# Graph message passing, then a normalised top-2 mixture-of-experts feed-forward layer

A Trainium2 kernel in raw Bass, and a series of changes to it. Each change is traced through the code, then its result is given.

Vector, Scalar and Tensor engines normalise `x` and store projected rows to `features`, while edges are sorted in blocks of 20 columns into per-tile pages through one-hot matrices, `M` and PSUM. The sync engine then loads the pages into `rec`, GpSimd gathers feature rows, and the Tensor engine sums them per tile for the residual, the norms and the router scores. Three parts of the tokens are routed in turn: GpSimd scatters tokens into `expert_in`, the expert feed-forward runs in groups of 256 rows, and answers go to `expert_out`, from which `fetch` gathers them for `final`. Most working buffers are two carvings of one region `U`, and rings are used in two halves. Order between engines and DMA queues comes only from counted semaphores.

## The inputs

The reference program's inputs, by name, type and shape:

~~~text
x: float32 [12500, 256]
src: int32 [212500]
dst: int32 [212500]
edge_weight: float32 [212500]
L0_gnn_W: float32 [256, 256]
L0_gnn_b: float32 [256]
L0_ffn_gamma: float32 [256]
L0_ffn_beta: float32 [256]
L0_ffn_Wr: float32 [256, 8]
L0_ffn_br: float32 [8]
L0_ffn_W1: float32 [8, 256, 512]
L0_ffn_b1: float32 [8, 512]
L0_ffn_W2: float32 [8, 512, 256]
L0_ffn_b2: float32 [8, 256]
~~~

## The kernel

This version passes the check below. Parts that the changes do not touch are left out, as marked.

~~~python
import concourse.bass as bass
from concourse import mybir
from contextlib import ExitStack
f32 = mybir.dt.float32
bf16 = mybir.dt.bfloat16
i32 = mybir.dt.int32
ALU = mybir.AluOpType
ACT = mybir.ActivationFunctionType
AX = mybir.AxisListType
class Steps:
    def __init__(self, engine, semaphore):
        self.engine, self.semaphore = engine, semaphore
        self.before, self.base, self.n = 0, 0, 0
    def __call__(self, instruction, held=None):
        self.n += 1
        instruction.then_inc(self.semaphore, 1)
        self.engine.wait_ge(self.semaphore, self.base + self.n)
        if held is not None:
            self.engine.sem_inc(held, 1)
    def enter(self, i, first, per_round):
        self.before, self.base, self.n, self.per_round = self.before + self.n, 0, 0, per_round
        self.base = (i - first) * per_round + self.before
    def leave(self, rounds):
        assert self.n == self.per_round, (self.n, self.per_round)
        self.before, self.base, self.n = self.before + rounds * self.per_round, 0, 0
        self.base = self.before
        self.before = self.before
    def straight(self):
        self.base = self.before
def ceil_div(a, b):
    return -(-a // b)
def _prod(shape):
    n = 1
    for s in shape:
        n *= s
    return n
def carve(region, parts):
    at, views = 0, []
    for shape, dt in parts:
        words = ceil_div(int(mybir.dt.size(dt)) * _prod(shape), 4)
        v = region[:, at:at + words]
        if dt != f32:
            v = v.bitcast(dt)
        v = v[:, 0:_prod(shape)]
        if len(shape) == 2:
            v = v.rearrange("p (a b) -> p a b", a=shape[0])
        if len(shape) == 3:
            v = v.rearrange("p (a b c) -> p a b c", a=shape[0], b=shape[1])
        views.append(v)
        at += words
    assert at <= region.shape[1], (at, region.shape)
    return views
def gnn_moe(nc, x, src, dst, edge_weight, gnn_W, gnn_b, gamma, beta, Wr, br, W1, b1_cols, W2, b2, out):
    P = 128
    N, D = x.shape
    E_EDGES = src.shape[0]
    NE, _, H = W1.shape
    KD, KH = D // P, H // P
    EPS = 1e-5
    TILES = ceil_div(N, P)
    PAIRS = TILES // 2
    LAST = N - (TILES - 1) * P
    R0, T0 = 125, 4
    ROUNDS0 = N // (R0 * T0)
    COLS = E_EDGES // P
    TAIL = E_EDGES - COLS * P
    BC = 20
    BLOCKS = ceil_div(COLS + 1, BC)
    EC = (BLOCKS + 1) * BC
    assert BLOCKS % 2 == 0 and 0 < TAIL < P
    NOBUCKET = 127
    W_ = BC + 2
    SL = 64
    CPT = 19
    CAP = CPT * P
    PAGES = CAP // SL
    PACK = 1 << 14
    GT = 256
    PARTS = [(0, 14), (14, 34), (34, PAIRS)]
    def groups_of(a, b):
        real = 2 * (min(b * 2 * P, N) - a * 2 * P)
        return (real + NE * (GT - 1)) // GT
    LATER = 3
    FFN_STEPS = [(PARTS[0][1] + LATER, PARTS[1][1] + 1, 2), (PARTS[1][1] + LATER, PAIRS, 4)]
    NG = [(b - a) * m for a, b, m in FFN_STEPS] + [ceil_div(groups_of(*PARTS[2]), 2) * 2]
# ... lines 86 to 89 left out
    GROUPS = sum(NG)
    SLOTS = GROUPS * GT
    MAXT = max(2 * (b - a) for a, b in PARTS)
    ctx = ExitStack()
    with ctx:
        def sb(name, shape, dt=f32):
            return ctx.enter_context(nc.sbuf_tensor(name, shape, dt))
        def sem(name):
            return ctx.enter_context(nc.semaphore(name))
        def sem2(name):
            return [sem(f"{name}{s}") for s in range(2)]
        features = nc.dram_tensor("features", [N + 1, D], f32, kind="Internal").ap()
        pages = nc.dram_tensor("pages", [TILES * PAGES, SL * 2], f32, kind="Internal").ap()
        tokens = nc.dram_tensor("tokens", [TILES * P, D], f32, kind="Internal").ap()
        residual = nc.dram_tensor("residual", [TILES * P, D], f32, kind="Internal").ap()
        expert_in = nc.dram_tensor("expert_in", [SLOTS, D], f32, kind="Internal").ap()
        expert_out = nc.dram_tensor("expert_out", [SLOTS, D], f32, kind="Internal").ap()
# ... lines 107 to 117 left out
        logits = sb("logits", [P, TILES, NE])
        slot = sb("slot", [P, TILES, 2], i32)
        gate = sb("gate", [P, 2, TILES])
        small0 = sb("small0", [P, 64])
        small = sb("small", [P, 64])
        ARENA = 42800
        U = sb("U", [P, ARENA])
        ps = ctx.enter_context(nc.psum_tensor("ps", [P, 8, 512], f32))
        (xin, xn0, xT0, hw_sb, src_raw, dst_raw, w_raw, fields, hi, bucket_no, oh_a, oh_b, reset, cum, prod,
         ohf_a, ohf_b, M_a, M_b, at_a, at_b) = carve(U, [
            ((T0, D), f32), ((T0, D), f32), ((T0 * KD, R0), f32), ((T0, D), f32),
            ((COLS + 1,), i32), ((COLS + 1,), i32), ((COLS + 1,), f32), ((EC, 2), f32), ((EC,), bf16),
            ((TILES, BC), bf16), ((TILES, W_), bf16), ((TILES, W_), bf16), ((TILES * W_,), bf16), ((TILES, W_), bf16),
            ((TILES, BC), bf16), ((TILES, BC), f32), ((TILES, BC), f32), ((BC, 2 * SL + 1), f32), ((BC, 2 * SL + 1), f32),
            ((BC, SL), f32), ((BC, SL), f32)])
        xin, xn0, hw_sb = xin[0:R0, :, :], xn0[0:R0, :, :], hw_sb[0:R0, :, :]
        oh, ohf, M, at_slot = (oh_a, oh_b), (ohf_a, ohf_b), (M_a, M_b), (at_a, at_b)
        seen = sb("seen", [P, TILES], i32)
        wrap = sb("wrap", [P, BC])
        slot_of = sb("slot_of", [P, BC])
        edge_f = [sb(f"edge_f{s}", [P, BC, 2]) for s in range(2)]
        lists = [sb(f"lists{s}", [P, 2 * SL + 1]) for s in range(2)]
        page = [sb(f"page{s}", [P, 2 * SL]) for s in range(2)]
        page_row = [sb(f"page_row{s}", [P, 1], i32) for s in range(2)]
        part_page, here, late, kept = (sb("part_page", [P, 2 * SL]), sb("here", [P, SL]), sb("late", [P, 2 * SL]),
                                       sb("kept", [P, 2 * SL]))
        st = sb("st", [P, 8])
        (rec, row_word, src_row, row_f, gathered, onehot_w, xpair, norm, tok, tokT, W1g, W2g, b2g, b1g, xs, xT, hT, ysb,
         tok_ring, y_ring, out_ring) = carve(U, [
            ((TILES * CPT, 2), f32), ((TILES * CPT,), i32), ((TILES * CPT,), i32), ((TILES * CPT,), f32),
            ((2 * CPT, D), f32), ((2 * CPT, P), f32), ((4, D), f32), ((2, D), f32), ((4, D), f32), ((2 * KD, P), f32),
# ... lines 149 to 153 left out
        KM = 2 * MAXT
# ... lines 155 to 162 left out
        AGG, TOKT, LOGIT, XT, HB, YB = 0, 2, 3, 4, 5, 7
# ... lines 164 to 182 left out
        s_out = sem("s_out")
        def hold(engine, semaphore, value):
            engine.wait_ge(semaphore, value)
            engine.sem_inc(s_held, 1)
        x_rounds = x.rearrange("(t p) d -> p t d", p=R0)
# ... lines 188 to 193 left out
        in_rows = expert_in.rearrange("(g p) d -> p g d", p=P)
        out_rows = expert_out.rearrange("(g p) d -> p g d", p=P)
        W1_e = W1.rearrange("e (k p) h -> p (e k) h", p=P)
        W2_e = W2.rearrange("e (k p) d -> p (e k) d", p=P)
        RUNS = [(0, 1, 0, 0, None), (1, PARTS[0][1] + 1, 0, 0, 0), (PARTS[0][1] + 1, FFN_STEPS[0][0], 0, 0, None),
                (FFN_STEPS[0][0], FFN_STEPS[0][0] + 1, 2, 0, None),
                (FFN_STEPS[0][0] + 1, FFN_STEPS[0][1], 2, 2, 1), (FFN_STEPS[0][1], FFN_STEPS[1][0], 0, 0, None),
                (FFN_STEPS[1][0], PAIRS - 1, 4, G0[1], None), (PAIRS - 1, PAIRS, 4, G0[1] + 4 * (PAIRS - 1 - FFN_STEPS[1][0]), None)]
        MIXED = PARTS[1][1] // 2
        def run_steps(engine, body, routed=None, own=None, per_step=None, begin=None):
            for a, b, m, g0, part in RUNS:
                if begin is not None:
                    begin(a)
                if b - a == 1:
                    body(a, [g0 + k for k in range(m)])
                elif b > a:
                    with engine.Fori(a, b) as p:
                        if own is not None:
                            own.enter(p, a, per_step)
                        body(p, [(p - a) * m + g0 + k for k in range(m)])
                    if own is not None:
                        own.leave(b - a)
                if part is not None and routed is not None:
                    routed(part)
        def is_first(p):
            return isinstance(p, int) and p == 0
        def is_last(p):
            return isinstance(p, int) and p == PAIRS - 1
        block = ctx.enter_context(nc.Block())
        @block.sync
        def _(sp):
# ... lines 225 to 234 left out
            for q in range(PAGES // 2):
                rows_q = TILES * 2
                sp.dma_start(pages[q * rows_q:q * rows_q + 112, :], zeros[0:112, 0:2 * SL]).then_inc(s_cleared, 16)
                sp.dma_start(pages[q * rows_q + 112:(q + 1) * rows_q, :], zeros[0:rows_q - 112, 0:2 * SL]).then_inc(s_cleared, 16)
            sp.dma_start(features[0:1, :], zeros[0:1, :]).then_inc(s_cleared, 16)
            def load_round0(i, first):
                if not first:
                    sp.wait_ge(s_xn0, i)
                sp.dma_start(xin, x_rounds[:, bass.ds(i * T0, T0), :]).then_inc(s_xin, 16)
            load_round0(0, True)
            with sp.Fori(1, ROUNDS0) as i:
                load_round0(i, False)
            with sp.Fori(0, GROUPS // 2) as i:
                sp.dma_start(in_rows[:, bass.ds(i * 4, 4), :],
                             zeros[:, None, :].broadcast_to([P, 4, D])).then_inc(s_exp_zero, 16)
            for s in range(2):
                sp.wait_ge(s_page_st[s], 16 * (BLOCKS // 2 + (s == 0)))
            sp.wait_ge(s_hw_st, 16 * ROUNDS0)
            TQ = TILES // 2
            for q in range(2):
                sp.dma_start(rec.rearrange("p (t c) f -> p t (c f)", t=TILES)[:, q * TQ:(q + 1) * TQ, :],
                             page_words[:, q * TQ:(q + 1) * TQ, :]).then_inc(s_rec_ld, 16)
            def load_up(g, h):
                e = sp.value_load(group_ids[0:1, bass.ds(g, 1)], min_val=0, max_val=NE - 1)
                if not (isinstance(g, int) and g < 2):
                    hold(sp, s_h, (g - 1) * KH)
                sp.dma_start(xs[:, 2 * h:2 * h + 2, :], in_rows[:, bass.ds(g * 2, 2), :]).then_inc(s_ld1[h], 16)
                sp.dma_start(W1g[:, KD * h:KD * h + KD, :], W1_e[:, bass.ds(e * KD, KD), :]).then_inc(s_ld1[h], 16)
                sp.dma_start(b1g[:, h, :], b1_cols[bass.ds(e, 1), :, :].rearrange("a p k -> p (a k)")).then_inc(s_ld1[h], 16)
            def load_down(g, h):
                e = sp.value_load(group_ids[0:1, bass.ds(g, 1)], min_val=0, max_val=NE - 1)
                if not (isinstance(g, int) and g < 2):
                    hold(sp, s_y, g - 1)
                sp.dma_start(W2g[:, KH * h:KH * h + KH, :], W2_e[:, bass.ds(e * KH, KH), :]).then_inc(s_ld2[h], 16)
                sp.dma_start(b2g[:, h:h + 1, :], b2[bass.ds(e, 1), :].partition_broadcast(P)).then_inc(s_ld2[h], 16)
            def store_pair(p, first):
                sp.wait_ge(s_tok, p + 1)
                sp.dma_start(res_tiles[:, bass.ds(p * 2, 2), :], xpair[:, 0:2, :]).then_inc(s_res_st[0], 16)
                sp.dma_start(tok_tiles[:, bass.ds(p * 2, 2), :], tok[:, 0:2, :]).then_inc(s_tok_st[0], 16)
            def sp_step(p, groups):
                m = len(groups)
                for k, g in enumerate(groups[:m // 2]):
# ... lines 277 to 285 left out
                if m == 2:
                    load_down(groups[1], 1)
            def sp_step_all(p, groups):
                sp_step(p, groups)
                if not is_first(p):
                    store_pair(p - 1, False)
                if not is_first(p):
                    sp.wait_ge(s_res_st[0], p * 16)
                load_x_single(p)
            def load_x_single(p):
                if is_last(p):
                    sp.dma_start(xpair[:, 0, :], x[(TILES - 2) * P:(TILES - 1) * P, :]).then_inc(s_x_ld[0], 16)
                    sp.dma_start(xpair[0:LAST, 1, :], x[(TILES - 1) * P:N, :]).then_inc(s_x_ld[0], 16)
                else:
                    sp.dma_start(xpair[:, 0:2, :], x_tiles[:, bass.ds(p * 2, 2), :]).then_inc(s_x_ld[0], 16)
            def load_dispatch(j, h, first):
                if not first:
                    sp.wait_ge(s_sent[h], (j - h) * 32)
                sp.dma_start(tok_ring[:, 2 * h:2 * h + 2, :], tok_tiles[:, bass.ds(j * 2, 2), :]).then_inc(s_tok_ld[h], 16)
                sp.dma_start(slot_st[h][:, :, :], slot[:, bass.ds(j * 2, 2), :]).then_inc(s_tok_ld[h], 16)
            def dispatch(part):
                a, b = PARTS[part]
                sp.wait_ge(s_routed, part + 1)
                sp.wait_ge(s_tok_st[0], b * 16)
                n = (b - a) // 2
                if a == 0:
                    load_dispatch(0, 0, True)
                    load_dispatch(1, 1, True)
                with sp.Fori(1 if a == 0 else 0, n) as i:
                    load_dispatch(i * 2 + a, 0, False)
                    load_dispatch(i * 2 + (a + 1), 1, False)
                if (b - a) % 2:
                    load_dispatch(b - 1, 0, False)
            def tokens_sent(p):
                for part in range(2):
                    if p == FFN_STEPS[part][0]:
                        for s in range(2):
                            sp.wait_ge(s_sent[s], 64 * PARTS[part][1] // 2)
            run_steps(sp, sp_step_all, dispatch, begin=tokens_sent)
            store_pair(PAIRS - 1, False)
            dispatch(2)
            def load_final(j, h, first):
                if not first:
                    hold(sp, s_out, j - 1)
                    sp.wait_ge(s_out_st[h], (j - h) * 8)
                sp.dma_start(out_ring[:, 2 * h:2 * h + 2, :], res_tiles[:, bass.ds(j * 2, 2), :]).then_inc(s_fetch_ld[h], 16)
                sp.dma_start(slot_st[h][:, :, :], slot[:, bass.ds(j * 2, 2), :]).then_inc(s_fetch_ld[h], 16)
            def store_final(j, h):
                sp.wait_ge(s_out, j + 1)
                sp.dma_start(out_tiles[:, bass.ds(j * 2, 2), :], out_ring[:, 2 * h:2 * h + 2, :]).then_inc(s_out_st[h], 16)
            for s in range(2):
                sp.wait_ge(s_sent[s], 64 * (ceil_div(PAIRS, 2) if s == 0 else PAIRS // 2))
            g2 = G0[2]
            load_up(g2, 0)
            load_down(g2, 0)
# ... lines 341 to 369 left out
            store_final(PAIRS - 2, 1)
            sp.wait_ge(s_out, PAIRS)
            sp.dma_start(out[(TILES - 2) * P:(TILES - 1) * P, :], out_ring[:, 0, :]).then_inc(s_out_st[0], 16)
            sp.dma_start(out[(TILES - 1) * P:N, :], out_ring[0:LAST, 1, :]).then_inc(s_out_st[0], 16)
            sp.wait_ge(s_out_st[0], 16 * (PAIRS // 2 + 2))
            sp.wait_ge(s_out_st[1], 16 * (PAIRS // 2))
        @block.gpsimd
        def _(pool):
# ... lines 378 to 390 left out
            for s in range(2):
                q.memset(M[s][:, :, 2 * SL:2 * SL + 1], 1.0)
            own(q.affine_select(out=lower[:, :], in_=ones[:, :], compare_op=ALU.is_gt, fill=0.0,
                                base=0, pattern=[[1, P]], channel_multiplier=-1))
            pool.sem_inc(s_pool_const, 1)
            def weights(k, s, first):
                hold(pool, s_slot_of, k + 1)
                if not first:
                    hold(pool, s_main, k - 1)
                q.tensor_tensor(M[s][:, :, 1:2 * SL:2], at_slot[s], edge_f[s][:, :, 1:2].broadcast_to([P, BC, SL]),
                                ALU.mult).then_inc(s_m2, 1)
            T = TILES
            def list_pages(k, s, first):
                hold(pool, s_lists, k + 1)
                if not first:
                    hold(pool, s_page_st[s], (k - s) * 8)
                ls = lists[s][0:T, :]
                pairs = ls[:, 0:2 * SL].rearrange("p (a f) -> p a f", f=2)
                fill, filled, full, still, number = (st[0:T, j:j + 1] for j in range(5))
                q.tensor_scalar(here[0:T, :], iota_row[0:T, 0:SL], fill, None, ALU.is_ge)
                own(q.tensor_tensor(filled, fill, ls[:, 2 * SL:2 * SL + 1], ALU.add), s_held)
                q.tensor_scalar(full, filled, float(SL), None, ALU.is_ge)
                q.tensor_scalar(still, filled, float(SL), None, ALU.is_lt)
                own(q.tensor_tensor(part_page[0:T, :].rearrange("p (a f) -> p a f", f=2), pairs,
                                    here[0:T, :, None].broadcast_to([T, SL, 2]), ALU.mult), s_held)
                q.tensor_copy(page_row[s][0:T, :], number)
                q.tensor_tensor(late[0:T, :], ls[:, 0:2 * SL], part_page[0:T, :], ALU.subtract)
                own(q.tensor_tensor(page[s][0:T, :], kept[0:T, :], part_page[0:T, :], ALU.add), s_held)
                if not (first and s == 0):
                    hold(pool, s_page_st[1 - s], (k + s) * 8 if s == 0 else (k + 1) * 8)
                q.indirect_dma_start(out=pages[:, :], out_offset=bass.IndirectOffsetOnAxis(ap=page_row[s][0:T, 0:1], axis=0),
                                     in_=page[s][0:T, :], in_offset=None, compute_op=ALU.bypass).then_inc(s_page_st[s], 16)
                q.tensor_tensor(number, number, full, ALU.add)
                own(q.tensor_scalar(kept[0:T, :], page[s][0:T, :], still, None, ALU.mult), s_held)
                q.tensor_scalar(full, full, -float(SL), None, ALU.mult)
                own(q.tensor_tensor(kept[0:T, :], kept[0:T, :], late[0:T, :], ALU.add), s_held)
                q.tensor_scalar(number, number, page_last[0:T, :], None, ALU.min)
                own(q.tensor_tensor(fill, filled, full, ALU.add), s_held)
                pool.sem_inc(s_listed, 1)
            SP_ = 6
# ... lines 431 to 445 left out
            list_pages(BLOCKS - 1, 1, False)
            pool.wait_ge(s_page_st[0], 16 * (BLOCKS // 2))
            pool.wait_ge(s_page_st[1], 16 * (BLOCKS // 2))
            own(q.tensor_copy(page_row[0][0:T, :], st[0:T, 4:5]))
            q.indirect_dma_start(out=pages[:, :], out_offset=bass.IndirectOffsetOnAxis(ap=page_row[0][0:T, 0:1], axis=0),
                                 in_=kept[0:T, :], in_offset=None, compute_op=ALU.bypass).then_inc(s_page_st[0], 16)
            pool.wait_ge(s_hw_st, 16 * ROUNDS0)
            def gather_tile(p, s):
                if not is_first(p):
                    hold(pool, s_agg, p * 2 + (s - 1))
                hold(pool, s_staged, p * 2 + (s + 1))
                for c in range(CPT):
                    q.indirect_dma_start(
                        out=gathered[:, s * CPT + c, :], out_offset=None, in_=features[:, :],
                        in_offset=bass.IndirectOffsetOnAxis(ap=idx[s][:, c:c + 1], axis=0),
                        compute_op=ALU.bypass).then_inc(s_gathered[s], 16)
            def gather_pair(p):
                gather_tile(p, 0)
                gather_tile(p, 1)
            def send(j, h, last):
                hold(pool, s_tok_ld[h], (j + (2 - h)) * 16)
                for t in range(2):
                    parts = LAST if last and t == 1 else P
                    for k in range(2):
                        q.indirect_dma_start(
                            out=expert_in[:, :],
                            out_offset=bass.IndirectOffsetOnAxis(ap=slot_st[h][0:parts, t, k:k + 1], axis=0),
                            in_=tok_ring[0:parts, 2 * h + t, :], in_offset=None,
                            compute_op=ALU.bypass).then_inc(s_sent[h], 16)
            def send_part(part):
                a, b = PARTS[part]
                with pool.Fori(0, (b - a) // 2) as i:
                    send(i * 2 + a, 0, False)
                    send(i * 2 + (a + 1), 1, False)
                if (b - a) % 2:
                    send(b - 1, 0, b == PAIRS)
            def gather_run(a, b):
                if a == 0:
                    gather_pair(0)
                    a = 1
                with pool.Fori(a, b) as p:
                    gather_pair(p)
            gather_run(0, PARTS[0][1] + 2)
            pool.wait_ge(s_exp_zero, 16 * (GROUPS // 2))
            send_part(0)
            gather_run(PARTS[0][1] + 2, PARTS[1][1] + 2)
            send_part(1)
            gather_run(PARTS[1][1] + 2, PAIRS)
            send_part(2)
            def fetch(j, h, first, last, answers):
                if not first:
                    hold(pool, s_out, j - 1)
                hold(pool, s_fetch_ld[h], (j + (2 - h)) * 16)
                for t in range(2):
                    parts = LAST if last and t == 1 else P
                    for k in range(2):
                        q.indirect_dma_start(
                            out=y_ring[0:parts, 4 * h + 2 * t + k, :], out_offset=None, in_=answers,
                            in_offset=bass.IndirectOffsetOnAxis(ap=slot_st[h][0:parts, t, k:k + 1], axis=0),
                            compute_op=ALU.bypass).then_inc(s_fetched[h], 16)
            for s in range(2):
                pool.wait_ge(s_y_st[s], 16 * (G0[2] // 2))
            earlier = expert_out[0:G0[2] * GT, :]
            fetch(0, 0, True, False, earlier)
            fetch(1, 1, True, False, earlier)
            with pool.Fori(1, MIXED) as i:
                fetch(i * 2, 0, False, False, earlier)
                fetch(i * 2 + 1, 1, False, False, earlier)
            for s in range(2):
                pool.wait_ge(s_y_st[s], 16 * (GROUPS // 2))
            with pool.Fori(MIXED, PAIRS // 2) as i:
                fetch(i * 2, 0, False, False, expert_out[:, :])
                fetch(i * 2 + 1, 1, False, False, expert_out[:, :])
            fetch(PAIRS - 1, 0, False, True, expert_out[:, :])
        @block.vector
        def _(dve):
            v = nc.vector
            step = Steps(dve, s_dve)
            v.memset(src_raw[:, COLS:COLS + 1], NOBUCKET * P)
            v.memset(dst_raw[:, COLS:COLS + 1], 0)
            v.memset(zeros[:, :], 0.0)
            v.memset(eps[:, :], EPS)
            v.memset(w_raw[:, COLS:COLS + 1], 0.0).then_inc(s_zero, 1)
# ... lines 529 to 551 left out
            def buckets(k, s, first):
                if not first:
                    dve.wait_ge(s_ohf, k - 1)
                v.tensor_tensor(oh[s][:, :, 2:W_], hi[:, None, bass.ds(k * BC, BC)].broadcast_to([P, TILES, BC]),
                                bucket_no, ALU.is_equal).then_inc(s_oh, 1)
            def places(k, s, first):
                dve.wait_ge(s_base, k + 1)
                step(v.scalar_tensor_tensor(oh[s][:, :, 1], ps[:, 4 + s, 0:TILES], -1.0, seen[:, :], ALU.add, ALU.add))
                step(v.tensor_tensor(seen[:, :], ps[:, 4 + s, P:P + TILES], seen[:, :], ALU.add))
                v.tensor_single_scalar(seen[:, :], seen[:, :], SL - 1, ALU.bitwise_and)
                step(v.tensor_tensor_scan(cum.rearrange("p b c -> p (b c)"), reset,
                                          oh[s].rearrange("p b c -> p (b c)"), 0.0, ALU.mult, ALU.add))
                step(v.tensor_tensor(prod, cum[:, :, 2:W_], oh[s][:, :, 2:W_], ALU.mult))
                n = TILES
                while n > 1:
                    h = n // 2
                    step(v.tensor_tensor(prod[:, 0:h, :], prod[:, 0:h, :], prod[:, n - h:n, :], ALU.add))
                    n -= h
                step(v.tensor_scalar(wrap[:, :], prod[:, 0, :], float(SL), -float(SL), ALU.is_ge, ALU.mult))
                if not first:
                    dve.wait_ge(s_m2, k - 1)
                    dve.wait_ge(s_main, k - 1)
                v.tensor_copy(edge_f[s][:, :, :], fields[:, bass.ds(k * BC, BC), :])
                step(v.tensor_tensor(slot_of[:, :], prod[:, 0, :], wrap[:, :], ALU.add))
                step(v.tensor_tensor(at_slot[s], iota_row[:, None, 0:SL].broadcast_to([P, BC, SL]),
                                     slot_of[:, :, None].broadcast_to([P, BC, SL]), ALU.is_equal))
                dve.sem_inc(s_slot_of, 1)
                v.tensor_tensor(M[s][:, :, 0:2 * SL:2], at_slot[s], edge_f[s][:, :, 0:1].broadcast_to([P, BC, SL]),
                                ALU.mult).then_inc(s_m1, 1)
            def norm0(i, first):
                dve.wait_ge(s_xin, i * 16 + 16)
                if not first:
                    dve.wait_ge(s_xT0_ps, i)
                stt, mv, rs = small0[0:R0, 0:24], small0[0:R0, 24:32], small0[0:R0, 32:36]
                dve.sem_inc(s_held, 1)
                for t in range(T0):
                    last = v.bn_stats(stt[:, 6 * t:6 * t + 6], xin[:, t, :])
                step(last, s_held)
                for t in range(T0):
                    last = v.bn_aggr(mv[:, 2 * t:2 * t + 2], stt[:, 6 * t:6 * t + 6])
                last.then_inc(s_var0, 1)
                dve.wait_ge(s_std0, i + 1)
                step(v.reciprocal(rs, rs))
                for t in range(T0):
                    last = v.tensor_scalar(xn0[:, t, :], xin[:, t, :], mv[:, 2 * t:2 * t + 1], rs[:, t:t + 1],
                                           ALU.subtract, ALU.mult)
                last.then_inc(s_xn0, 1)
            SA, SN = 14, 2
            def two_blocks(i, first):
                buckets(i * 2 + 1, 1, first)
                places(i * 2, 0, first)
                buckets(i * 2 + 2, 0, False)
                places(i * 2 + 1, 1, first)
            buckets(0, 0, True)
            two_blocks(0, True)
            norm0(0, True)
            with dve.Fori(1, ROUNDS0) as i:
                step.enter(i, 1, 2 * SA + SN)
                two_blocks(i, False)
                norm0(i, False)
            step.leave(ROUNDS0 - 1)
            with dve.Fori(ROUNDS0, BLOCKS // 2) as i:
                step.enter(i, ROUNDS0, 2 * SA)
                two_blocks(i, False)
            step.leave(BLOCKS // 2 - ROUNDS0)
            dve.wait_ge(s_rec_ld, 16 * 2)
            step(v.tensor_copy(row_word, rec[:, :, 0]))
            step(v.tensor_single_scalar(src_row, row_word, PACK - 1, ALU.bitwise_and))
            v.tensor_scalar(src_row, src_row, float(N), None, ALU.min)
            step(v.tensor_single_scalar(row_word, row_word, 14, ALU.arith_shift_right))
            step(v.tensor_copy(row_f, row_word))
            dve.sem_inc(s_split, 1)
            def onehots(t, s, first):
                dve.wait_ge(s_staged, t + 1)
                if not first:
                    dve.wait_ge(s_agg, t - 1)
                for c in range(CPT):
                    last = v.tensor_scalar(onehot_w[:, s * CPT + c, :], iota_row[:, :], row_w[s][:, c, 0:1],
                                           row_w[s][:, c, 1:2], ALU.is_equal, ALU.mult)
                last.then_inc(s_onehot, 1)
            def residual_sum(p):
                dve.wait_ge(s_x_ld[0], p * 16 + (32 if is_last(p) else 16))
                for s in range(2):
                    dve.wait_ge(s_agg, p * 2 + (s + 1))
                    last = v.tensor_tensor(xpair[:, s, :], xpair[:, s, :], ps[:, AGG + s, 0:D], ALU.add)
                    last.then_inc(s_x1, 1)
                dve.wait_ge(s_x1, p * 2 + 2)
            def norms(p, first):
# ... lines 640 to 657 left out
                if not first:
                    dve.wait_ge(s_tokT_ps, p)
                    dve.wait_ge(s_tok_st[0], p * 16)
                v.tensor_tensor(tok[:, 0:2, :], n, rows[:, 2:3, :].broadcast_to([P, 2, D]), ALU.add).then_inc(s_tok, 1)
            def scores(p):
                dve.wait_ge(s_logit_ps, p + 1)
                v.tensor_tensor(logits[:, bass.ds(p * 2, 2), :], ps[:, LOGIT, 0:2 * NE].rearrange("p (t e) -> p t e", t=2),
                                br_row[:, None, :].broadcast_to([P, 2, NE]), ALU.add).then_inc(s_logit, 1)
            def move_xT(g):
                dve.wait_ge(s_xT_ps, g + 1)
                if not (isinstance(g, int) and g == 0):
                    dve.wait_ge(s_h_ps, g * KH)
                v.tensor_copy(xT[:, :, :], ps[:, XT, :].rearrange("p (k t) -> p k t", k=KD)).then_inc(s_xT, 1)
            def add_b2(g, h):
                dve.wait_ge(s_y_ps, g + 1)
                if not (isinstance(g, int) and g < 2):
                    dve.wait_ge(s_y_st[h], (g - h) * 8)
                v.tensor_tensor(ysb[:, 2 * h:2 * h + 2, :], ps[:, YB, :].rearrange("p (j d) -> p j d", j=2),
                                b2g[:, h:h + 1, :].broadcast_to([P, 2, D]), ALU.add).then_inc(s_y, 1)
            def experts(groups, k0):
                for k, g in enumerate(groups):
                    move_xT(g)
                    if not (isinstance(g, int) and g == 0):
                        add_b2(g - 1, (k0 + k + 1) % 2)
            SD = 8
# ... lines 683 to 695 left out
            def route(part):
# ... lines 697 to 700 left out
                L = logits[:, t0:t0 + nt, :]
                def wide(z):
                    return z[:, 0:nt, None].broadcast_to([P, nt, NE])
# ... lines 704 to 718 left out
                if b == PAIRS:
                    for k in range(2):
                        z = oh12[:, (k + 1) * nt - 1, :]
                        step(v.tensor_scalar(z, z, real_row[:, 0:1], None, ALU.mult))
                dve.wait_ge(s_exp, part + 1)
                g1, g2 = gate[:, 0, t0:t0 + nt], gate[:, 1, t0:t0 + nt]
                step(v.tensor_scalar(m1[:, 0:nt], m2[:, 0:nt], 1.0, None, ALU.add))
# ... lines 726 to 735 left out
                dve.sem_inc(s_rhist, 1)
                dve.wait_ge(s_rprefix, part + 1)
                first_, end_ = rsmall[:, 1, :], rsmall[:, 2, :]
                step(v.tensor_scalar(rcount[:, :], ps[:, LOGIT, 2 * P:2 * P + NE], float(GT - 1), None, ALU.add))
# ... lines 740 to 765 left out
            def final(j, h, last):
                hold(dve, s_fetched[h], (j + (2 - h)) * 32)
                for k in range(2):
# ... lines 769 to 773 left out
                    if k == 0:
                        step(ins)
                ins.then_inc(s_out, 1)
            g2 = G0[2]
            move_xT(g2)
# ... lines 779 to 802 left out
        def _(act):
            a = nc.scalar
            act.wait_ge(s_zero, 1)
            def convert(k, s, first):
                act.wait_ge(s_oh, k + 1)
                if not first:
                    act.wait_ge(s_main, k - 1)
                a.activation(ohf[s], oh[s][:, :, 2:W_], ACT.Copy).then_inc(s_ohf, 1)
            def lists_out(k, s, first):
                act.wait_ge(s_main, k + 1)
                if not first:
                    act.wait_ge(s_listed, k - 1)
                a.activation(lists[s][0:TILES, :], ps[0:TILES, 6 + s, 0:2 * SL + 1], ACT.Copy).then_inc(s_lists, 1)
            def round0(i, first):
                act.wait_ge(s_var0, i + 1)
# ... lines 818 to 822 left out
                if not first:
                    act.wait_ge(s_hw_st, i * 16)
                a.activation(hw_sb.rearrange("p t d -> p (t d)").rearrange("p (q c) -> p q c", q=2),
                             ps[0:R0, 2:4, :], ACT.Copy).then_inc(s_hw, 1)
                act.wait_ge(s_hw, i + 1)
                act.dma_start(feat_rounds[:, bass.ds(i * T0, T0), :], hw_sb).then_inc(s_hw_st, 16)
            act.wait_ge(s_oh, 1)
            convert(0, 0, True)
# ... lines 831 to 849 left out
            def stage(t, s, first):
                if not first:
                    act.wait_ge(s_gathered[s], (t - s) * (CPT * 8))
                    act.wait_ge(s_onehot, t - 1)
                a.activation(row_w[s][:, :, 0], row_f[:, bass.ds(t * CPT, CPT)], ACT.Copy)
                a.activation(row_w[s][:, :, 1], rec[:, bass.ds(t * CPT, CPT), 1], ACT.Copy)
                a.activation(idx[s][:, :], src_row[:, bass.ds(t * CPT, CPT)], ACT.Copy).then_inc(s_staged, 1)
            def stds(p):
                for r in range(2):
                    act.wait_ge(s_var, p * 2 + (r + 1))
                    a.activation(small[:, 16:18], small[:, 13:16:2], ACT.Sqrt, bias=eps[:, :]).then_inc(s_std, 1)
            def move_tokT(p, first):
                act.wait_ge(s_tokT_ps, p + 1)
                if not first:
                    act.wait_ge(s_logit_ps, p)
                a.activation(tokT[:, :, :], ps[:, TOKT, :].rearrange("p (k t) -> p k t", k=2 * KD), ACT.Copy).then_inc(s_tokT, 1)
            def gelu(g, h):
                for k in range(KH):
                    if k % 2 == 0:
                        act.wait_ge(s_h_ps, g * KH + (k + 2))
                    if k == 0 and not (isinstance(g, int) and g == 0):
                        act.wait_ge(s_y_ps, g)
                    a.activation(hT[:, k, :], ps[:, HB + k // 2, GT * (k % 2):GT * (k % 2) + GT],
                                 ACT.Gelu, bias=b1g[:, h, k:k + 1]).then_inc(s_h, 1)
            def store_y(g, h):
                act.wait_ge(s_y, g + 1)
                act.dma_start(out_rows[:, bass.ds(g * 2, 2), :], ysb[:, 2 * h:2 * h + 2, :]).then_inc(s_y_st[h], 16)
            def experts(groups, k0):
                for k, g in enumerate(groups):
                    gelu(g, (k0 + k) % 2)
                    if not (isinstance(g, int) and g == 0):
                        store_y(g - 1, (k0 + k + 1) % 2)
            def act_step(p, groups):
# ... lines 883 to 892 left out
                experts(groups[m:], m)
            def weigh(part):
                nt = 2 * (PARTS[part][1] - PARTS[part][0])
                act.wait_ge(s_gap, part + 1)
                a.activation(m2[:, 0:nt], pick[:, 0:nt], ACT.Exp).then_inc(s_exp, 1)
            act.wait_ge(s_split, 1)
# ... lines 899 to 916 left out
        def _(pe):
            mm = nc.tensor.matmul
            def T(out_, in_, n):
                return nc.tensor.transpose(out_, in_, ident[0:n, 0:n])
            pe.wait_ge(s_const_ld, 16 * 6)
            pe.wait_ge(s_pool_const, 1)
            def bases(k, s):
                pe.wait_ge(s_oh, k + 1)
                for c in range(BC):
                    mm(ps[:, 4 + s, 0:TILES], lower_bf[:, :], oh[s][:, :, 2 + c], start=(c == 0), stop=(c == BC - 1))
                for c in range(BC):
                    last = mm(ps[:, 4 + s, P:P + TILES], ones_bf[:, :], oh[s][:, :, 2 + c], start=(c == 0), stop=(c == BC - 1))
                last.then_inc(s_base, 1)
            def place(k, s, first):
                pe.wait_ge(s_ohf, k + 1)
                pe.wait_ge(s_m1, k + 1)
                pe.wait_ge(s_m2, k + 1)
                if not first:
                    pe.wait_ge(s_lists, k - 1)
                for c in range(BC):
                    last = mm(ps[0:TILES, 6 + s, 0:2 * SL + 1], ohf[s][:, :, c], M[s][:, c, :], start=(c == 0), stop=(c == BC - 1))
                last.then_inc(s_main, 1)
# ... lines 939 to 972 left out
            place(BLOCKS - 1, 1, False)
            pe.wait_ge(s_hw, ROUNDS0)
            pe.wait_ge(s_lists, BLOCKS)
            pe.wait_ge(s_split, 1)
            def sum_tile(p, s):
                pe.wait_ge(s_gathered[s], p * (CPT * 16) + CPT * 16)
                pe.wait_ge(s_onehot, p * 2 + (s + 1))
                if not is_first(p):
                    pe.wait_ge(s_x1, p * 2 + (s - 1))
                for c in range(CPT):
                    last = mm(ps[:, AGG + s, 0:D], onehot_w[:, s * CPT + c, :], gathered[:, s * CPT + c, :],
                              start=(c == 0), stop=(c == CPT - 1))
                last.then_inc(s_agg, 1)
            def transpose_tokens(p, first):
                pe.wait_ge(s_tok, p + 1)
                for t in range(2):
                    for k in range(KD):
                        j = t * KD + k
                        last = T(ps[:, TOKT, j * P:(j + 1) * P], tok[:, t, k * P:(k + 1) * P], P)
                last.then_inc(s_tokT_ps, 1)
            def router(p, first):
                pe.wait_ge(s_tokT, p + 1)
                if not first:
                    pe.wait_ge(s_logit, p)
                for t in range(2):
                    for k in range(KD):
                        last = mm(ps[:, LOGIT, t * NE:(t + 1) * NE], tokT[:, t * KD + k, :], Wr_sb[:, k, :],
                                  start=(k == 0), stop=(k == KD - 1))
                last.then_inc(s_logit_ps, 1)
            def expert_T(g, h):
                pe.wait_ge(s_ld1[h], (g - h) * 24 + 48)
                for j in range(2):
                    for k in range(KD):
                        last = T(ps[:, XT, k * GT + j * P:k * GT + (j + 1) * P], xs[:, 2 * h + j, k * P:(k + 1) * P], P)
                last.then_inc(s_xT_ps, 1)
            def expert_up(g, h):
                pe.wait_ge(s_xT, g + 1)
                if not (isinstance(g, int) and g == 0):
                    pe.wait_ge(s_h, g * KH)
                for k in range(KH):
                    for j in range(KD):
# ... lines 1014 to 1016 left out
            def expert_down(g, h):
                pe.wait_ge(s_h, g * KH + KH)
                pe.wait_ge(s_ld2[h], (g - h) * 16 + 32)
                if not (isinstance(g, int) and g == 0):
                    pe.wait_ge(s_y, g)
                for j in range(2):
                    for k in range(KH):
# ... lines 1024 to 1026 left out
            def experts_before(g, h):
                expert_T(g, h)
            def experts_after(g, h):
                if not (isinstance(g, int) and g == 0):
                    expert_down(g - 1, 1 - h)
                expert_up(g, h)
            def pe_step(p, groups):
# ... lines 1034 to 1050 left out
                if not is_first(p):
                    router(p - 1, isinstance(p, int) and p == 1)
            def count(part):
                pe.wait_ge(s_rhist, part + 1)
                mm(ps[:, LOGIT, P:P + NE], lower[:, :], rsmall[:, 0, :], start=True, stop=True)
                mm(ps[:, LOGIT, 2 * P:2 * P + NE], ones[:, :], rsmall[:, 0, :], start=True, stop=True).then_inc(s_rprefix, 1)
# ... lines 1057 to 1075 left out
def kernel(**inputs):
# ... lines 1077 to 1090 left out
    for name, value in given.items():
        a = _np.ascontiguousarray(value)
        arrays[f"in_{name}"] = a
        args.append(nc.dram_tensor(f"in_{name}", a.shape, _mybir.dt.from_np(a.dtype), kind="ExternalInput").ap())
    out = nc.dram_tensor("out", arrays["in_x"].shape, f32, kind="ExternalOutput").ap()
# ... lines 1096 to 1099 left out
~~~

## The check

Each version is built for the chip and then run in the instruction-level simulator with its race detector on. The run must end, and the outputs must be finite and agree with the reference within bounds. A version can fail by a data race (a PSUM bank conflict among them), a semaphore race, a deadlock, NaN or inf, wrong values, a read of memory that it has not written, or a refusal by the build. The simulator fills memory that was never written with NaN and refuses most reads of bytes that still belong to an earlier tile.

## Change 1, to the kernel above

~~~diff
--- before.py
+++ after.py
@@ -124,17 +124,16 @@
         U = sb("U", [P, ARENA])
         ps = ctx.enter_context(nc.psum_tensor("ps", [P, 8, 512], f32))
         (xin, xn0, xT0, hw_sb, src_raw, dst_raw, w_raw, fields, hi, bucket_no, oh_a, oh_b, reset, cum, prod,
-         ohf_a, ohf_b, M_a, M_b, at_a, at_b) = carve(U, [
+         ohf_a, ohf_b, M_a, M_b) = carve(U, [
             ((T0, D), f32), ((T0, D), f32), ((T0 * KD, R0), f32), ((T0, D), f32),
             ((COLS + 1,), i32), ((COLS + 1,), i32), ((COLS + 1,), f32), ((EC, 2), f32), ((EC,), bf16),
             ((TILES, BC), bf16), ((TILES, W_), bf16), ((TILES, W_), bf16), ((TILES * W_,), bf16), ((TILES, W_), bf16),
-            ((TILES, BC), bf16), ((TILES, BC), f32), ((TILES, BC), f32), ((BC, 2 * SL + 1), f32), ((BC, 2 * SL + 1), f32),
-            ((BC, SL), f32), ((BC, SL), f32)])
+            ((TILES, BC), bf16), ((TILES, BC), f32), ((TILES, BC), f32), ((BC, 2 * SL + 1), f32), ((BC, 2 * SL + 1), f32)])
         xin, xn0, hw_sb = xin[0:R0, :, :], xn0[0:R0, :, :], hw_sb[0:R0, :, :]
-        oh, ohf, M, at_slot = (oh_a, oh_b), (ohf_a, ohf_b), (M_a, M_b), (at_a, at_b)
+        oh, ohf, M = (oh_a, oh_b), (ohf_a, ohf_b), (M_a, M_b)
         seen = sb("seen", [P, TILES], i32)
         wrap = sb("wrap", [P, BC])
-        slot_of = sb("slot_of", [P, BC])
+        slot_of = [sb(f"slot_of{s}", [P, BC]) for s in range(2)]
         edge_f = [sb(f"edge_f{s}", [P, BC, 2]) for s in range(2)]
         lists = [sb(f"lists{s}", [P, 2 * SL + 1]) for s in range(2)]
         page = [sb(f"page{s}", [P, 2 * SL]) for s in range(2)]
@@ -257,7 +256,7 @@
             def load_up(g, h):
                 e = sp.value_load(group_ids[0:1, bass.ds(g, 1)], min_val=0, max_val=NE - 1)
                 if not (isinstance(g, int) and g < 2):
-                    hold(sp, s_h, (g - 1) * KH)
+                    sp.wait_ge(s_h, (g - 1) * KH)
                 sp.dma_start(xs[:, 2 * h:2 * h + 2, :], in_rows[:, bass.ds(g * 2, 2), :]).then_inc(s_ld1[h], 16)
                 sp.dma_start(W1g[:, KD * h:KD * h + KD, :], W1_e[:, bass.ds(e * KD, KD), :]).then_inc(s_ld1[h], 16)
                 sp.dma_start(b1g[:, h, :], b1_cols[bass.ds(e, 1), :, :].rearrange("a p k -> p (a k)")).then_inc(s_ld1[h], 16)
@@ -397,8 +396,11 @@
                 hold(pool, s_slot_of, k + 1)
                 if not first:
                     hold(pool, s_main, k - 1)
-                q.tensor_tensor(M[s][:, :, 1:2 * SL:2], at_slot[s], edge_f[s][:, :, 1:2].broadcast_to([P, BC, SL]),
-                                ALU.mult).then_inc(s_m2, 1)
+                for c in range(BC):
+                    v = M[s][:, c, 0:2 * SL].rearrange("p (a f) -> p a f", f=2)
+                    last = q.tensor_scalar(v[:, :, 1], iota_row[:, 0:SL], slot_of[s][:, c:c + 1], edge_f[s][:, c, 1:2],
+                                           ALU.is_equal, ALU.mult)
+                last.then_inc(s_m2, 1)
             T = TILES
             def list_pages(k, s, first):
                 hold(pool, s_lists, k + 1)
@@ -492,7 +494,7 @@
             send_part(1)
             gather_run(PARTS[1][1] + 2, PAIRS)
             send_part(2)
-            def fetch(j, h, first, last, answers):
+            def fetch(j, h, first, last):
                 if not first:
                     hold(pool, s_out, j - 1)
                 hold(pool, s_fetch_ld[h], (j + (2 - h)) * 16)
@@ -500,23 +502,22 @@
                     parts = LAST if last and t == 1 else P
                     for k in range(2):
                         q.indirect_dma_start(
-                            out=y_ring[0:parts, 4 * h + 2 * t + k, :], out_offset=None, in_=answers,
+                            out=y_ring[0:parts, 4 * h + 2 * t + k, :], out_offset=None, in_=expert_out[:, :],
                             in_offset=bass.IndirectOffsetOnAxis(ap=slot_st[h][0:parts, t, k:k + 1], axis=0),
                             compute_op=ALU.bypass).then_inc(s_fetched[h], 16)
             for s in range(2):
                 pool.wait_ge(s_y_st[s], 16 * (G0[2] // 2))
-            earlier = expert_out[0:G0[2] * GT, :]
-            fetch(0, 0, True, False, earlier)
-            fetch(1, 1, True, False, earlier)
+            fetch(0, 0, True, False)
+            fetch(1, 1, True, False)
             with pool.Fori(1, MIXED) as i:
-                fetch(i * 2, 0, False, False, earlier)
-                fetch(i * 2 + 1, 1, False, False, earlier)
+                fetch(i * 2, 0, False, False)
+                fetch(i * 2 + 1, 1, False, False)
             for s in range(2):
                 pool.wait_ge(s_y_st[s], 16 * (GROUPS // 2))
             with pool.Fori(MIXED, PAIRS // 2) as i:
-                fetch(i * 2, 0, False, False, expert_out[:, :])
-                fetch(i * 2 + 1, 1, False, False, expert_out[:, :])
-            fetch(PAIRS - 1, 0, False, True, expert_out[:, :])
+                fetch(i * 2, 0, False, False)
+                fetch(i * 2 + 1, 1, False, False)
+            fetch(PAIRS - 1, 0, False, True)
         @block.vector
         def _(dve):
             v = nc.vector
@@ -572,12 +573,13 @@
                     dve.wait_ge(s_m2, k - 1)
                     dve.wait_ge(s_main, k - 1)
                 v.tensor_copy(edge_f[s][:, :, :], fields[:, bass.ds(k * BC, BC), :])
-                step(v.tensor_tensor(slot_of[:, :], prod[:, 0, :], wrap[:, :], ALU.add))
-                step(v.tensor_tensor(at_slot[s], iota_row[:, None, 0:SL].broadcast_to([P, BC, SL]),
-                                     slot_of[:, :, None].broadcast_to([P, BC, SL]), ALU.is_equal))
+                step(v.tensor_tensor(slot_of[s][:, :], prod[:, 0, :], wrap[:, :], ALU.add))
                 dve.sem_inc(s_slot_of, 1)
-                v.tensor_tensor(M[s][:, :, 0:2 * SL:2], at_slot[s], edge_f[s][:, :, 0:1].broadcast_to([P, BC, SL]),
-                                ALU.mult).then_inc(s_m1, 1)
+                for c in range(BC):
+                    m = M[s][:, c, 0:2 * SL].rearrange("p (a f) -> p a f", f=2)
+                    last = v.tensor_scalar(m[:, :, 0], iota_row[:, 0:SL], slot_of[s][:, c:c + 1], edge_f[s][:, c, 0:1],
+                                           ALU.is_equal, ALU.mult)
+                last.then_inc(s_m1, 1)
             def norm0(i, first):
                 dve.wait_ge(s_xin, i * 16 + 16)
                 if not first:
@@ -596,7 +598,7 @@
                     last = v.tensor_scalar(xn0[:, t, :], xin[:, t, :], mv[:, 2 * t:2 * t + 1], rs[:, t:t + 1],
                                            ALU.subtract, ALU.mult)
                 last.then_inc(s_xn0, 1)
-            SA, SN = 14, 2
+            SA, SN = 13, 2
             def two_blocks(i, first):
                 buckets(i * 2 + 1, 1, first)
                 places(i * 2, 0, first)
~~~

The change builds `M` column by column with `tensor_scalar` from a doubled `slot_of` in place of `at_slot`, sets `SA` to 13, lets every `fetch` read all of `expert_out`, and makes one `hold` in `load_up` a plain wait. Two things are to be checked: whether `slot_of[s]` is rewritten only after both engines have read it, and whether early `fetch` calls read only finished rows of `expert_out`.

`slot_of[s]` is written in `places` under `step`, which waits for it before `dve.sem_inc(s_slot_of, 1)`. Past the first two blocks, `dve.wait_ge(s_m2, k - 1)` and `dve.wait_ge(s_main, k - 1)` stand in front. `weights` raises `s_m2` on the last of its 20 columns. The Trainium skill's GPSIMD Engine Reference says an instruction completes when all eight cores are done, and each core takes instructions in turn, so count k-1 covers block k-2, the previous user of that half. `place` raises `s_main` after waiting on `s_m1`, so Vector's 20 reads are over too. Without the `at_slot` step, `places` makes 13 calls of `step` where it made 14, matching `SA`.

Early `fetch` calls cover j = 0 to 33, since `MIXED` is 34 // 2 = 17. The waits `s_y_st[s] >= 16 * (G0[2] // 2)` precede them, and each `store_y` adds 16 for 256 rows, so rows below `G0[2] * GT` are stored. Pairs 0 to 33 are parts 0 and 1, whose groups come before `G0[2]`, and `expert_out[:, :]` and the former `earlier` both start at row 0, so each index names the same finished row. `load_up` still waits for `(g - 1) * KH`.

Verdict: it passes the check.

Result: the version passed the check.

## Change 2, on top of change 1

This one passes the check and is taken as given; a later change starts from it.

~~~diff
--- before.py
+++ after.py
@@ -256,14 +256,14 @@
             def load_up(g, h):
                 e = sp.value_load(group_ids[0:1, bass.ds(g, 1)], min_val=0, max_val=NE - 1)
                 if not (isinstance(g, int) and g < 2):
-                    sp.wait_ge(s_h, (g - 1) * KH)
+                    hold(sp, s_h, (g - 1) * KH)
                 sp.dma_start(xs[:, 2 * h:2 * h + 2, :], in_rows[:, bass.ds(g * 2, 2), :]).then_inc(s_ld1[h], 16)
                 sp.dma_start(W1g[:, KD * h:KD * h + KD, :], W1_e[:, bass.ds(e * KD, KD), :]).then_inc(s_ld1[h], 16)
                 sp.dma_start(b1g[:, h, :], b1_cols[bass.ds(e, 1), :, :].rearrange("a p k -> p (a k)")).then_inc(s_ld1[h], 16)
             def load_down(g, h):
                 e = sp.value_load(group_ids[0:1, bass.ds(g, 1)], min_val=0, max_val=NE - 1)
                 if not (isinstance(g, int) and g < 2):
-                    hold(sp, s_y, g - 1)
+                    sp.wait_ge(s_y, g - 1)
                 sp.dma_start(W2g[:, KH * h:KH * h + KH, :], W2_e[:, bass.ds(e * KH, KH), :]).then_inc(s_ld2[h], 16)
                 sp.dma_start(b2g[:, h:h + 1, :], b2[bass.ds(e, 1), :].partition_broadcast(P)).then_inc(s_ld2[h], 16)
             def store_pair(p, first):
~~~

## Change 3, on top of change 2

~~~diff
--- before.py
+++ after.py
@@ -199,10 +199,8 @@
                 (FFN_STEPS[0][0] + 1, FFN_STEPS[0][1], 2, 2, 1), (FFN_STEPS[0][1], FFN_STEPS[1][0], 0, 0, None),
                 (FFN_STEPS[1][0], PAIRS - 1, 4, G0[1], None), (PAIRS - 1, PAIRS, 4, G0[1] + 4 * (PAIRS - 1 - FFN_STEPS[1][0]), None)]
         MIXED = PARTS[1][1] // 2
-        def run_steps(engine, body, routed=None, own=None, per_step=None, begin=None):
+        def run_steps(engine, body, routed=None, own=None, per_step=None):
             for a, b, m, g0, part in RUNS:
-                if begin is not None:
-                    begin(a)
                 if b - a == 1:
                     body(a, [g0 + k for k in range(m)])
                 elif b > a:
@@ -263,7 +261,7 @@
             def load_down(g, h):
                 e = sp.value_load(group_ids[0:1, bass.ds(g, 1)], min_val=0, max_val=NE - 1)
                 if not (isinstance(g, int) and g < 2):
-                    sp.wait_ge(s_y, g - 1)
+                    hold(sp, s_y, g - 1)
                 sp.dma_start(W2g[:, KH * h:KH * h + KH, :], W2_e[:, bass.ds(e * KH, KH), :]).then_inc(s_ld2[h], 16)
                 sp.dma_start(b2g[:, h:h + 1, :], b2[bass.ds(e, 1), :].partition_broadcast(P)).then_inc(s_ld2[h], 16)
             def store_pair(p, first):
@@ -315,12 +313,7 @@
                     load_dispatch(i * 2 + (a + 1), 1, False)
                 if (b - a) % 2:
                     load_dispatch(b - 1, 0, False)
-            def tokens_sent(p):
-                for part in range(2):
-                    if p == FFN_STEPS[part][0]:
-                        for s in range(2):
-                            sp.wait_ge(s_sent[s], 64 * PARTS[part][1] // 2)
-            run_steps(sp, sp_step_all, dispatch, begin=tokens_sent)
+            run_steps(sp, sp_step_all, dispatch)
             store_pair(PAIRS - 1, False)
             dispatch(2)
             def load_final(j, h, first):
~~~

The change removes `tokens_sent` and the `begin` argument of `run_steps`, so the sync engine no longer waits for the full count of `s_sent` before the expert runs inside the loop, and restores `hold` in `load_down`. Two things are to be checked: whether the `s_y` wait protects `W2g` and `b2g` from early reloading, and whether `load_up` reads `expert_in` only after the writes of `send` have landed.

`load_down` waits for `s_y >= g - 1` inside `hold` exactly as the plain line did. By then `add_b2` has finished group g-2, the previous user of the half, having read `b2g` and having waited on `s_y_ps` for the products of `W2g`. This place holds.

Each `send` issues four scatters of 16 into `expert_in`, so `s_sent[h]` rises by 64. Part 0 has 14 pairs, seven sends per half, 448 in all. `dispatch(0)` ends with `load_dispatch` for j = 12 and j = 13, which wait for (j - h) * 32 = 384, six sends. Steps 15 and 16 wait on token and residual counts. Step 17 is the first with groups, 0 and 1, and `load_up` has no `s_h` wait for g < 2. It reads `in_rows` while the seventh send of either half can still be writing those rows, so `xs` can take zeros in place of tokens. Step 37 has the same gap for part 1, 1024 waited against 1088, but step 17 comes first. The read of `expert_in` races.

Verdict: it fails with a data race.

Result: the version failed with a data race.

~~~text
RaceCondition: Single-core race (core 0)
READ(expert_in) without proper synchronization with prior op WRITE(expert_in) that updates s_sent0 to 400, but this READ only waited on s_sent0 >= 384. Both are SDMA packets (numbered per (queue, engine) ring, over the whole run, in the order their producers registered them): prior is packet #741 on SWDGE queue 0 (qPoolDynamic) engine 6; current is packets on HWDGE queue of SP (qSPDynamicHW) engines 0,1,2,3,4,5,6,7,8,9,10,11,12,13,14,15 (#216 on engine 0): different DMA queues, and nothing but a waited semaphore orders packets across queues. Remedy: wait the earlier DMA's semaphore before issu [cut]
[cut]
~~~

## Change 4, to the kernel above

~~~diff
--- before.py
+++ after.py
@@ -249,7 +249,7 @@
                              zeros[:, None, :].broadcast_to([P, 4, D])).then_inc(s_exp_zero, 16)
             for s in range(2):
                 sp.wait_ge(s_page_st[s], 16 * (BLOCKS // 2 + (s == 0)))
-            sp.wait_ge(s_hw_st, 16 * ROUNDS0)
+            sp.wait_ge(s_slot_of, BLOCKS)
             TQ = TILES // 2
             for q in range(2):
                 sp.dma_start(rec.rearrange("p (t c) f -> p t (c f)", t=TILES)[:, q * TQ:(q + 1) * TQ, :],
@@ -257,7 +257,7 @@
             def load_up(g, h):
                 e = sp.value_load(group_ids[0:1, bass.ds(g, 1)], min_val=0, max_val=NE - 1)
                 if not (isinstance(g, int) and g < 2):
-                    hold(sp, s_h, (g - 1) * KH)
+                    sp.wait_ge(s_h, (g - 1) * KH)
                 sp.dma_start(xs[:, 2 * h:2 * h + 2, :], in_rows[:, bass.ds(g * 2, 2), :]).then_inc(s_ld1[h], 16)
                 sp.dma_start(W1g[:, KD * h:KD * h + KD, :], W1_e[:, bass.ds(e * KD, KD), :]).then_inc(s_ld1[h], 16)
                 sp.dma_start(b1g[:, h, :], b1_cols[bass.ds(e, 1), :, :].rearrange("a p k -> p (a k)")).then_inc(s_ld1[h], 16)
~~~

The change replaces the sync engine's wait on `s_hw_st` before the `rec` loads with a wait on `s_slot_of`, and makes `hold` on `s_h` in `load_up` a plain wait. Two things are to be checked: whether every store out of `hw_sb` has finished before `rec` overwrites shared bytes of `U`, and whether the `s_h` wait keeps `xs`, `W1g` and `b1g` intact for their readers.

`hw_sb` starts at word 1024 + 1024 + 1000 = 3048 of `U`, and `rec` is carved from word 0 with 38 words for each of `TILES` tiles, so its second load reaches the shared bytes. `round0` reads `hw_sb` with `act.dma_start(...).then_inc(s_hw_st, 16)`. Its own guard, `act.wait_ge(s_hw_st, i * 16)`, covers only earlier rounds: the last round waits for 16 * (ROUNDS0 - 1) and then issues one more store. `s_slot_of` counts blocks whose slots Vector has found in `places`. The preceding `s_page_st` waits already imply it, since `list_pages` follows `place`, which needs `M` built from that count. GpSimd's own `s_hw_st` wait stands after its last page store. The last store from `hw_sb` and the `rec` load are on different queues with no awaited count between them.

In `load_up` the plain wait still asks for `s_h >= (g - 1) * KH`, the end of `gelu` for group g-2, which follows that group's transposes and up products, so `xs`, `W1g` and `b1g` are safe. The overwrite of `hw_sb` is a race, and `features` can receive page words.

Verdict: it fails with a data race.

Result: the version failed with a data race.

~~~text
RaceCondition: Single-core race (core 0)
WRITE(U) without proper synchronization with prior op READ(U) that updates s_hw_st to 400, but this WRITE only waited on s_hw_st >= 384. Both are SDMA packets (numbered per (queue, engine) ring, over the whole run, in the order their producers registered them): prior is packets on HWDGE queue of Activation (qActDynamicHW) engines 0,1,2,3,4 (#24 on engine 0); current is packets on HWDGE queue of SP (qSPDynamicHW) engines 0,1,2,3,4,5,6,7,8,9,10,11,12,13,14,15 (#138 on engine 0): different DMA queues, and nothing but a waited semaphore orders packets across queues. Remedy: wait the earlier DMA's  [cut]
[cut]
~~~
